# A change to a kernel

A Trainium2 kernel in Tile for eight cores. Each change is traced through the code before it is run; then its result is given, and at the end why.

## The inputs

From the reference program:

~~~python
kernel_name = 'mk_adj_preln_d2_adj_r2_2b9f6e'
~~~

The reference program's inputs, by name, type and shape, before any split over the cores:

~~~text
x: bfloat16 [3327, 256]
adj: bfloat16 [3327, 3327]
L0_gnn_W_sa: bfloat16 [256, 256]
L0_gnn_a_sa: bfloat16 [1, 512]
L0_gnn_W_gcnb: bfloat16 [256, 256]
L0_gnn_b_gcnb: bfloat16 [256]
L0_gnn_Wa: bfloat16 [1, 512]
L0_gnn_ba: bfloat16 [1]
L0_gnn_Wb: bfloat16 [1, 512]
L0_gnn_bb: bfloat16 [1]
L1_gnn_W: bfloat16 [256, 256]
L1_gnn_b: bfloat16 [256]
~~~

## The kernel

This version passes the check below.

~~~python
from concourse import mybir
import concourse.bass as bass
from concourse.masks import make_identity
BF = mybir.dt.bfloat16
F32 = mybir.dt.float32
U16 = mybir.dt.uint16
ALU = mybir.AluOpType
ACT = mybir.ActivationFunctionType
N = 3327
D = 256
R = 416
HX = 262
CH = [(0, 128), (128, 128), (256, 128), (384, 32)]
H1 = 256
W2 = R - H1
EPS = 1e-5
BIG = 32768.0
def input_shard_spec():
    return {}
def kernel(tc, ins, outs):
    with tc.sbuf_pool(name="sb", bufs=1) as sb, tc.psum_pool(name="ps", bufs=1) as ps, tc.manual_schedule():
        def group(name, w):
            return [sb.tile([128, 8, w], BF, name=f"{name}{c}", tag=f"{name}{c}") for c in range(3)] + [
                sb.tile([128, 2, w], BF, name=f"{name}3", tag=f"{name}3")]
        hg, h2g, og = group("hg", HX), group("h2g", D), group("og", D)
        with tc.collective(replica_groups=[list(range(8))], shared_outs=[t[:] for t in hg + h2g + og], sems=12) as cc:
            body(tc, ins, outs, sb, ps, cc, hg, h2g, og)
        out = outs[0]
        sp, act = tc.nc.sync, tc.nc.scalar
        for c in range(3):
            sp.dma_start(out=out[0:7 * R, :].rearrange("(r l) f -> l r f", l=R)[c * 128:(c + 1) * 128],
                         in_=og[c][:, 0:7, :])
            act.dma_start(out=out[2911 + c * 128:2911 + (c + 1) * 128, :], in_=og[c][:, 7, :])
        for r in range(8):
            o = r * R + 384 - (r == 7)
            act.dma_start(out=out[o:o + 32, :].rearrange("(t p) f -> p t f", t=2),
                          in_=og[3][r * 16:(r + 1) * 16, :, :])
def body(tc, ins, outs, sb, ps, cc, hg, h2g, og):
    nc = tc.nc
    x, adj = ins["x"], ins["adj"]
    pe, dve, act, pool, sp = nc.tensor, nc.vector, nc.scalar, nc.gpsimd, nc.sync
    def S(shape, dt, name, tag=None):
        return sb.tile(shape, dt, name=name, tag=tag or name)
    def P(shape, dt, tag, bufs=1):
        return ps.tile(shape, dt, name=f"p_{tag}", tag=tag, bufs=bufs)
    def TR(shape, dt=F32):
        return P(shape, dt, "tr", 3)
    pid = sp.partition_id()
    base = nc.s_assert_within(sp.snap(pid * R - (pid + 1) // 8), 0, N - R,
                               skip_runtime_bounds_check_because="pid is in range(8)")
    rows = S([12, 128], BF, "rows")
    act.dma_start(out=rows[0:4, :], in_=ins["L0_gnn_a_sa"][0, :].rearrange("(q p) -> q p", p=128))
    wsa = S([128, 2, D], BF, "wsa")
    act.dma_start(out=wsa[:], in_=ins["L0_gnn_W_sa"].rearrange("(k p) o -> p k o", p=128))
    act.dma_start(out=rows[4:8, :], in_=ins["L0_gnn_Wa"][0, :].rearrange("(q p) -> q p", p=128))
    act.dma_start(out=rows[8:12, :], in_=ins["L0_gnn_Wb"][0, :].rearrange("(q p) -> q p", p=128))
    dum = S([1, 1], F32, "dum")
    dve.memset(dum[:], 0.0)
    act.activation(dum[:], dum[:], ACT.Exp)
    xo = S([128, 4, D], BF, "xo")
    sp.dma_start(out=xo[:, 0:3, :], in_=x[bass.ds(base, 384), :].rearrange("(c p) f -> p c f", p=128))
    sp.dma_start(out=xo[:32, 3, :], in_=x[bass.ds(base + 384, 32), :])
    A = [S([104, 4, 832], BF, f"A{b}") for b in range(4)]
    for b in range(4):
        segs = [(0, 832 * b, 832)] if b < 3 else [(0, 2496, 416), (417, 2912, 415)]
        for o, s, n in segs:
            sp.dma_start(out=A[b][:, :, o:o + n],
                         in_=adj[bass.ds(base, R), s:s + n].rearrange("(c p) f -> p c f", p=104))
    wb = S([128, 2, 258], BF, "wb")
    sp.dma_start(out=wb[:, :, 0:D], in_=ins["L0_gnn_W_gcnb"].rearrange("(k p) o -> p k o", p=128))
    brow = S([1, 258], BF, "brow")
    sp.dma_start(out=brow[:, 0:D], in_=ins["L0_gnn_b_gcnb"][:].rearrange("(a f) -> a f", a=1))
    sp.dma_start(out=brow[:, D:D + 1], in_=ins["L0_gnn_ba"][:].rearrange("(a f) -> a f", a=1))
    sp.dma_start(out=brow[:, D + 1:D + 2], in_=ins["L0_gnn_bb"][:].rearrange("(a f) -> a f", a=1))
    w1 = S([128, 2, D], BF, "w1")
    sp.dma_start(out=w1[:], in_=ins["L1_gnn_W"].rearrange("(k p) o -> p k o", p=128))
    b1bc = S([128, D], BF, "b1bc")
    sp.dma_start(out=b1bc[:], in_=ins["L1_gnn_b"][:].partition_broadcast(128))
    ident = S([128, 128], BF, "ident")
    make_identity(nc, ident[:])
    identf = S([128, 128], F32, "identf")
    make_identity(nc, identf[:])
    ones = S([128, 1], BF, "ones")
    pool.memset(ones[:], 1.0)
    onesf = S([128, 1], F32, "onesf")
    pool.memset(onesf[:], 1.0)
    one_row = S([1, 128], BF, "one_row")
    pool.memset(one_row[:], 1.0)
    zrow = S([1, 512], BF, "zrow")
    pool.memset(zrow[:], 0.0)
    mhalf = S([128, 1], F32, "mhalf")
    pool.memset(mhalf[:], -0.5)
    hx = S([128, 4, HX], BF, "hx")
    pool.memset(hx[:, :, D:D + 2], 1.0)
    pool.memset(A[3][:, :, R:R + 1], 0.0)
    def zero_bank(t):
        pe.matmul(t, zrow[:, 0:128], zrow[:], start=True, stop=False, skip_group_check=True)
    rt = TR([128, 12], BF)
    pe.transpose(rt[:], rows[:], ident[:12, :12])
    rc = S([128, 12], BF, "rc")
    dve.tensor_copy(rc[:], rt[:])
    wT = S([128, 2, D], BF, "wT")
    wtp = TR([128, 2, D], BF)
    for oc in range(2):
        for k in range(2):
            pe.transpose(wtp[:, oc, k * 128:(k + 1) * 128], wsa[:, k, oc * 128:(oc + 1) * 128], ident[:])
    dve.tensor_copy(wT[:], wtp[:])
    abc = S([128, 4, 128], BF, "abc")
    dve.tensor_copy(abc[:], rc[:, 0:4].unsqueeze(2).to_broadcast([128, 4, 128]))
    vps = TR([128, 2, D])
    for s in range(2):
        for oc in range(2):
            pe.matmul(vps[:, s, :], abc[:, 2 * s + oc, :], wT[:, oc, :], start=(oc == 0), stop=(oc == 1))
    vbc = S([128, 2, D], F32, "vbc")
    act.copy(vbc[:], vps[:])
    dve.tensor_copy(wb[:, :, D], rc[:, 4:6])
    dve.tensor_copy(wb[:, :, D + 1], rc[:, 8:10])
    wg = S([128, 2, 2], BF, "wg")
    dve.tensor_copy(wg[:, :, 0], rc[:, 6:8])
    dve.tensor_copy(wg[:, :, 1], rc[:, 10:12])
    xn = S([128, 4, D], F32, "xn")
    scr = S([128, D], F32, "scr")
    st = S([128, 4, 6], F32, "st")
    mv = S([128, 4, 2], F32, "mv")
    rstd = S([128, 4], F32, "rstd")
    nmr = S([128, 4], F32, "nmr")
    sl = S([128, 4], F32, "sl")
    sr = S([128, 4], F32, "sr")
    ve = S([128, 4], F32, "ve")
    def norm_stats(c):
        n = CH[c][1]
        dve.bn_stats(st[:n, c, :], xo[:n, c, :])
        dve.bn_aggr(mv[:n, c, :], st[:n, c, :])
        dve.tensor_scalar(ve[:n, c:c + 1], mv[:n, c, 1:2], EPS, None, op0=ALU.add)
        pool.tensor_tensor(rstd[:n, c:c + 1], ve[:n, c:c + 1], mhalf[:n, :], op=ALU.pow)
    def norm_apply(c):
        n = CH[c][1]
        cs = slice(c, c + 1)
        dve.scalar_tensor_tensor(nmr[:n, cs], mv[:n, c, 0:1], -1.0, rstd[:n, cs], op0=ALU.mult, op1=ALU.mult)
        act.activation(hx[:n, c, 0:D], xo[:n, c, :], ACT.Relu, bias=nmr[:n, cs], scale=rstd[:n, cs])
        dve.tensor_scalar(xn[:n, c, :], xo[:n, c, :], rstd[:n, cs], nmr[:n, cs], op0=ALU.mult, op1=ALU.add)
        dve.scalar_tensor_tensor(scr[:n, :], xn[:n, c, :], 0.0, vbc[:n, 1, :], op0=ALU.max, op1=ALU.mult,
                                 accum_out=sr[:n, cs])
        dve.tensor_scalar(hx[:n, c, D + 2:D + 4].bitcast(F32), sr[:n, cs], -0.99, None, op0=ALU.mult)
        act.activation(hx[:n, c, D + 4:D + 6].bitcast(F32), sr[:n, cs], ACT.Exp, scale=-0.01)
    norm_stats(0)
    norm_stats(1)
    norm_apply(0)
    norm_stats(2)
    norm_apply(1)
    norm_stats(3)
    norm_apply(2)
    norm_apply(3)
    def bcast(cc, dst, src, c, sem):
        if c < 3:
            inc = cc.remote_dma_broadcast_einops(dst[c][:].bitcast(U16), src[:, c, :].bitcast(U16), remote_sem=sem,
                                                 repeat="R p f -> S p R f")
        else:
            inc = cc.remote_dma_broadcast_einops(dst[3][:].bitcast(U16).rearrange("p t f -> p (t f)"),
                                                 src[:32, 3, :].bitcast(U16),
                                                 remote_sem=sem, repeat="R (t p) f -> S (R p) (t f)",
                                                 sizes=dict(t=2))
        cc.wait_inc(sem, inc, acquire=[dst[c][:]])
    sems = cc.sems
    for c in range(4):
        bcast(cc, hg, hx, c, sems[c])
    prs = {}
    for b in range(4):
        for c in range(3):
            prs[(b, c)] = [(2 * b, c), (2 * b + 1, c)]
    prs[(None, 3)] = [(0, 3), (1, 3)]
    Ar = S([104, 4, 2, 8, 16], BF, "Ar")
    def gather_rem(b):
        src = A[b][:].rearrange("i c (r l) -> i c r l", l=R)
        for t in range(2):
            lo = 384 + 16 * t
            pool.tensor_copy(Ar[:, :, t, 2 * b:2 * b + 2, :], src[:, :, :, lo:lo + 16])
    adjT, mT = {}, {}
    def transp(key, eng):
        b, _ = key
        tp = TR([128, 2, 512], BF)
        for k, (r, c) in enumerate(prs[key]):
            for ci in range(4):
                if c < 3:
                    off = (r % 2) * R + c * 128
                    src = A[b][:, ci, off:off + 128]
                else:
                    src = Ar[:, ci, r, :, :].rearrange("i r l -> i (r l)")
                pe.transpose(tp[:, k, ci * 104:(ci + 1) * 104], src, ident[:104, :104])
        at = S([128, 2, R], BF, f"adjT{b}_{c}")
        if eng is act:
            act.copy(at[:], tp[:, :, 0:R])
        else:
            dve.tensor_copy(at[:], tp[:, :, 0:R])
        mt = S([128, 2, R], BF, f"mT{b}_{c}")
        dve.tensor_scalar(mt[:], at[:], 0.0, -BIG, op0=ALU.is_equal, op1=ALU.mult)
        adjT[key], mT[key] = at, mt
    cu = S([128, 4], F32, "cu")
    sln = S([128, R], F32, "sln")
    def left_scores():
        for c, (o, n) in enumerate(CH):
            dve.scalar_tensor_tensor(scr[:n, :], xn[:n, c, :], 0.0, vbc[:n, 0, :], op0=ALU.max, op1=ALU.mult,
                                     accum_out=sl[:n, c:c + 1])
        slp = TR([128, R])
        slb = S([128, 4, 128], F32, "slb")
        for c, (o, n) in enumerate(CH):
            dve.tensor_copy(slb[:n, c, :], sl[:n, c:c + 1].to_broadcast([n, 128]))
            pe.matmul(slp[:, o:o + n], slb[:n, c, :], identf[:n, :n], start=True, stop=True)
        act.mul(sln[:], slp[:], -0.99)
        for c, (o, n) in enumerate(CH):
            act.activation(cu[:n, c:c + 1], sl[:n, c:c + 1], ACT.Exp, scale=0.01)
    hT = S([128, 2, R], BF, "hT")
    def own_hT():
        tp = TR([128, 2, 512], BF)
        for d in range(2):
            for c, (o, n) in enumerate(CH):
                pe.transpose(tp[:, d, o:o + n], hx[:n, c, d * 128:(d + 1) * 128], ident[:n, :n])
        act.copy(hT[:], tp[:, :, 0:R])
    bank = {}
    for t in ("A1", "A2", "E2"):
        bank[t] = P([128, 512], F32, t)
        zero_bank(bank[t][:])
    for i in range(3):
        transp((0, i), act)
    left_scores()
    own_hT()
    engs = [act, dve, act, dve, act, act, dve, act, dve]
    i = 0
    for b in range(1, 4):
        for c in range(3):
            transp((b, c), engs[i])
            i += 1
    for b in range(4):
        gather_rem(b)
    transp((None, 3), act)
    seq = [(b, c) for c in range(3) for b in range(4)] + [(None, 3)]
    hv = [S([128, 8, 258], BF, f"hv{c}", f"A{c}") for c in range(3)] + [S([128, 2, 258], BF, "hv3")]
    A1 = bank["A1"][:].rearrange("p (d n) -> p d n", d=2)
    A2 = bank["A2"][:, 0:2 * W2].rearrange("p (d n) -> p d n", d=2)
    E1 = [P([128, 512], F32, f"E1{c}") for c in range(2)]
    E2 = bank["E2"][:, 0:2 * W2].rearrange("p (d n) -> p d n", d=2)
    T2 = bank["E2"][:, 2 * W2:3 * W2]
    e1, e2 = {}, {}
    def weights(s, lo, n, store):
        key = seq[s]
        w = sb.tile([128, 2, n], F32, name="w", tag=f"w{lo}", bufs=3)
        for k, (r, c) in enumerate(prs[key]):
            dve.scalar_tensor_tensor(w[:, k, :], sln[:, lo:lo + n], hg[c][:, r, D + 2:D + 4].bitcast(F32),
                                     mT[key][:, k, lo:lo + n], op0=ALU.add, op1=ALU.min)
        e = sb.tile([128, 2, n], BF, name="e", tag=f"e{lo}", bufs=6 if lo == 0 else 11)
        act.activation(e[:], w[:], ACT.Exp)
        store[s] = e
    def values(s):
        for r, c in prs[seq[s]]:
            pool.tensor_scalar(hv[c][:, r, :], hg[c][:, r, 0:258], hg[c][:, r, D + 4:D + 6].bitcast(F32), 1.0,
                               op0=ALU.mult, op1=ALU.mult)
    def agg_a(s, dst, lo, n):
        key = seq[s]
        for k, (r, c) in enumerate(prs[key]):
            for d in range(2):
                pe.matmul(dst[:, d, :], hg[c][:, r, d * 128:(d + 1) * 128], adjT[key][:, k, lo:lo + n],
                          start=False, stop=False, skip_group_check=True)
    def agg_e1(s):
        for k, (r, c) in enumerate(prs[seq[s]]):
            for i in range(2):
                pe.matmul(E1[i][:, 0:258], e1[s][:, k, i * 128:(i + 1) * 128], hv[c][:, r, :],
                          start=(s == 0 and k == 0), stop=(s == 12 and k == 1))
    def agg_e2(s):
        for k, (r, c) in enumerate(prs[seq[s]]):
            for d in range(2):
                pe.matmul(E2[:, d, :], hv[c][:, r, d * 128:(d + 1) * 128], e2[s][:, k, :],
                          start=False, stop=False, skip_group_check=True)
    def sum_e2(ss):
        g = 0
        for s in ss:
            for k, (r, c) in enumerate(prs[seq[s]]):
                pe.matmul(T2[32 * g:32 * g + 1, :], hv[c][:, r, D:D + 1], e2[s][:, k, :],
                          start=False, stop=False, skip_group_check=True, tile_position=(0, 32 * g))
                g += 1
    AT = S([128, 2, R], BF, "AT")
    x05 = S([128, 4, D], F32, "x05")
    t1 = S([128, 4, D], F32, "t1")
    g = S([128, 4, 2], F32, "g")
    ET = S([128, 2, R], BF, "ET")
    x1 = S([128, 4, D], F32, "x1")
    y = S([128, 4, D], F32, "y")
    h2 = S([128, 4, D], BF, "h2")
    st2 = S([128, 4, 6], F32, "st2")
    mv2 = S([128, 4, 2], F32, "mv2")
    ve2 = S([128, 4], F32, "ve2")
    rs2 = S([128, 4], F32, "rs2")
    nm2 = S([128, 4], F32, "nm2")
    ca = S([128, 4], F32, "ca")
    def gcn_branch(c):
        o, n = CH[c]
        xb = TR([128, 258])
        for d in range(2):
            pe.matmul(xb[:n, :], AT[:, d, o:o + n], wb[:, d, :], start=(d == 0), stop=False, skip_group_check=True)
        pe.matmul(xb[:n, :], one_row[:, :n], brow[:], start=False, stop=False, skip_group_check=True)
        for d in range(2):
            pe.matmul(xb[:n, D:D + 2], hT[:, d, o:o + n], wg[:, d, :], start=False, stop=(d == 1),
                      skip_group_check=True)
        act.activation(g[:n, c, :], xb[:n, D:D + 2], ACT.Tanh, scale=0.5)
        dve.tensor_scalar(g[:n, c, :], g[:n, c, :], 0.5, 0.5, op0=ALU.mult, op1=ALU.add)
        dve.tensor_scalar(t1[:n, c, :], xb[:n, 0:D], g[:n, c, 1:2], None, op0=ALU.mult)
    def gate(c, total):
        n = CH[c][1]
        cs = slice(c, c + 1)
        dve.scalar_tensor_tensor(ca[:n, cs], cu[:n, cs], EPS, total, op0=ALU.mult, op1=ALU.add)
        dve.reciprocal(ca[:n, cs], ca[:n, cs])
        dve.tensor_tensor(ca[:n, cs], g[:n, c, 0:1], ca[:n, cs], op=ALU.mult)
    def attn_branch(c):
        o, n = CH[c]
        cs = slice(c, c + 1)
        xa = TR([128, D])
        for d in range(2):
            pe.matmul(xa[:n, :], ET[:, d, o:o + n], wsa[:, d, :], start=(d == 0), stop=(d == 1))
        dve.scalar_tensor_tensor(y[:n, c, :], xa[:n, :], ca[:n, cs], t1[:n, c, :], op0=ALU.mult, op1=ALU.add)
        act.activation(y[:n, c, :], y[:n, c, :], ACT.Tanh, scale=0.5)
    def norm2(c):
        n = CH[c][1]
        cs = slice(c, c + 1)
        dve.scalar_tensor_tensor(x1[:n, c, :], y[:n, c, :], 0.5, x05[:n, c, :], op0=ALU.mult, op1=ALU.add)
        dve.bn_stats(st2[:n, c, :], x1[:n, c, :])
        dve.bn_aggr(mv2[:n, c, :], st2[:n, c, :])
        dve.tensor_scalar(ve2[:n, cs], mv2[:n, c, 1:2], EPS, None, op0=ALU.add)
        pool.tensor_tensor(rs2[:n, cs], ve2[:n, cs], mhalf[:n, :], op=ALU.pow)
    def norm2_apply(c):
        n = CH[c][1]
        cs = slice(c, c + 1)
        dve.scalar_tensor_tensor(nm2[:n, cs], mv2[:n, c, 0:1], -1.0, rs2[:n, cs], op0=ALU.mult, op1=ALU.mult)
        act.activation(h2[:n, c, :], x1[:n, c, :], ACT.Relu, bias=nm2[:n, cs], scale=rs2[:n, cs])
        bcast(cc, h2g, h2, c, sems[4 + c])
    LAG = 3
    n2 = 0
    for s in range(13 + LAG):
        if s < 13:
            weights(s, 0, H1, e1)
            values(s)
            agg_a(s, A1, 0, H1)
        if s == 12:
            act.copy(AT[:, :, 0:H1], A1)
        if s >= 4 and n2 < 9:
            weights(n2, H1, W2, e2)
            n2 += 1
        if s >= LAG:
            agg_e1(s - LAG)
    pool.tensor_scalar(x05[:, 0:2, :], xo[:, 0:2, :], 0.5, 1.0, op0=ALU.add, op1=ALU.mult)
    esb = S([128, 2, D], BF, "esb")
    act.copy(esb[:, 0, :], E1[0][:, 0:D])
    dve.tensor_copy(esb[:, 1, :], E1[1][:, 0:D])
    gcn_branch(0)
    gcn_branch(1)
    for c in range(2):
        gate(c, E1[c][:, D:D + 1])
    def a2e2(s):
        if s < 13:
            agg_a(s, A2, H1, W2)
        if s >= LAG:
            agg_e2(s - LAG)
            if (s - LAG) % 2 == 1:
                sum_e2([s - LAG - 1, s - LAG])
            elif s - LAG == 12:
                sum_e2([12])
    for s in range(2):
        a2e2(s)
    for c in range(2):
        tp = TR([128, 2, 128], BF)
        for d in range(2):
            pe.transpose(tp[:, d, :], esb[:, c, d * 128:(d + 1) * 128], ident[:])
        if c == 0:
            act.copy(ET[:, :, 0:128], tp[:])
        else:
            dve.tensor_copy(ET[:, :, 128:256], tp[:])
    for s in range(2, 5):
        a2e2(s)
    attn_branch(0)
    attn_branch(1)
    weights(9, H1, W2, e2)
    norm2(0)
    norm2(1)
    weights(10, H1, W2, e2)
    for s in range(5, 10):
        a2e2(s)
    norm2_apply(0)
    norm2_apply(1)
    pool.tensor_scalar(x05[:, 2:3, :], xo[:, 2:3, :], 0.5, 1.0, op0=ALU.add, op1=ALU.mult)
    pool.tensor_scalar(x05[:32, 3:4, :], xo[:32, 3:4, :], 0.5, 1.0, op0=ALU.add, op1=ALU.mult)
    weights(11, H1, W2, e2)
    weights(12, H1, W2, e2)
    for s in range(10, 13):
        a2e2(s)
    act.copy(AT[:, :, H1:R], A2)
    for s in range(13, 13 + LAG):
        a2e2(s)
    t2s = S([128, W2], F32, "t2s")
    act.copy(ET[:, :, H1:R], E2)
    dve.tensor_copy(t2s[:], T2)
    gcn_branch(2)
    gcn_branch(3)
    for c in (2, 3):
        o, n = CH[c]
        tcol = TR([128, 1])
        pe.matmul(tcol[:n, :], t2s[:, o - H1:o - H1 + n], onesf[:], start=True, stop=True)
        gate(c, tcol[:n, :])
    attn_branch(2)
    attn_branch(3)
    dp = TR([128, 512])
    zero_bank(dp[:])
    for q in range(0, 13, 2):
        gi = 0
        for s in seq[q:q + 2]:
            for k in range(2):
                pe.matmul(dp[32 * gi:32 * gi + 1, 0:R], ones[:], mT[s][:, k, :], start=False, stop=False,
                          skip_group_check=True, tile_position=(0, 32 * gi))
                gi += 1
    norm2(2)
    norm2(3)
    norm2_apply(2)
    norm2_apply(3)
    degr = S([128, R], F32, "degr")
    act.mul(degr[:], dp[:, 0:R], 1.0 / BIG)
    deg = S([128, 4], F32, "deg")
    dinv = S([128, 4], F32, "dinv")
    deg1 = S([128, 4], F32, "deg1")
    dg = S([128, 4, 128], BF, "dg")
    dcol = TR([128, 4])
    for c, (o, n) in enumerate(CH):
        pe.matmul(dcol[:n, c:c + 1], degr[:, o:o + n], onesf[:], start=True, stop=True)
    for c, (o, n) in enumerate(CH):
        cs = slice(c, c + 1)
        dve.tensor_scalar(deg[:n, cs], dcol[:n, cs], 26.0 * 128.0, 1.0, op0=ALU.add, op1=ALU.max)
        dve.reciprocal(dinv[:n, cs], deg[:n, cs])
        dve.tensor_scalar(deg1[:n, cs], deg[:n, cs], 1.0, None, op0=ALU.add)
        pool.tensor_scalar(dg[:n, c, :n], ident[:n, :n], deg1[:n, cs], 1.0, op0=ALU.mult, op1=ALU.mult)
    CT = S([128, 2, R], BF, "CT")
    ob = S([128, 4, D], BF, "ob")
    z = S([128, 4, D], F32, "z", "xn")
    HALF = [(0, H1), (H1, R)]
    C = [[P([128, 512], F32, t) for t in tt] for tt in (("A1", "E10"), ("E11", "A2"))]
    def agg2(hf, s, k, start=False, stop=False):
        lo, hi = HALF[hf]
        r, c = prs[seq[s]][k]
        for d in range(2):
            pe.matmul(C[hf][d][:, 0:hi - lo], h2g[c][:, r, d * 128:(d + 1) * 128], adjT[seq[s]][:, k, lo:hi],
                      start=start, stop=stop, skip_group_check=True)
    def own2(hf):
        lo, hi = HALF[hf]
        for c in (2 * hf, 2 * hf + 1):
            o, n = CH[c]
            for d in range(2):
                pe.matmul(C[hf][d][:, o - lo:o - lo + n], h2[:n, c, d * 128:(d + 1) * 128], dg[:n, c, :n],
                          start=False, stop=False, skip_group_check=True)
    for s in range(8):
        for k in range(2):
            for hf in range(2):
                agg2(hf, s, k, start=(s == 0 and k == 0))
    own2(0)
    own2(1)
    for hf, (lo, hi) in enumerate(HALF):
        for s in range(8, 13):
            for k in range(2):
                agg2(hf, s, k, stop=(s == 12))
        act.copy(CT[:, 0, lo:hi], C[hf][0][:, 0:hi - lo])
        dve.tensor_copy(CT[:, 1, lo:hi], C[hf][1][:, 0:hi - lo])
        if hf == 0:
            continue
        for c in range(4):
            o, n = CH[c]
            zp = TR([128, D])
            for d in range(2):
                pe.matmul(zp[:n, :], CT[:, d, o:o + n], w1[:, d, :], start=(d == 0), stop=(d == 1))
            dve.scalar_tensor_tensor(z[:n, c, :], zp[:n, :], dinv[:n, c:c + 1], b1bc[:n, :],
                                     op0=ALU.mult, op1=ALU.add)
            dve.scalar_tensor_tensor(ob[:n, c, :], z[:n, c, :], 0.0, x1[:n, c, :], op0=ALU.max, op1=ALU.add)
            bcast(cc, og, ob, c, sems[8 + c])
~~~

## The check

Each version is built for the chip and then run in the instruction-level simulator with its race detector on. The run must end, and the outputs must be finite and agree with the reference within bounds. A version can fail by a data race, a semaphore race, a deadlock, NaN or inf, wrong values, a read of memory that it has not written, or a refusal by the build. The simulator fills memory that was never written with NaN and refuses most reads of bytes that still belong to an earlier tile. Tile gives a tile its slot at its first write; tiles of one tag take their slots in the order in which the code first writes them, while other ready work may be reordered; a deadlock over slots is found when the kernel is built. The race detector takes semaphore waits and drains, with what follows from them, as order. Queue order serves between TensorE's matmuls and transposes, except in the row-tile case below; on another engine it does not order a compute instruction's write after an earlier compute instruction's read, whatever the distance. It also counts as data races, when nothing orders them, two engines on one PSUM bank and 32-partition quadrant, reads included; two matmuls from different row tiles of one tiling mode into one bank and quadrant; and two Pool instructions in which different Q7 cores both read or both write the same 16 partitions, the cores being counted from each operand's start partition. A wait on an engine's compute instruction covers its earlier compute instructions. Most reads of SBUF or PSUM bytes last written under another tensor's name are refused, padding included.

## Change 1, to the kernel above

~~~diff
--- before.py
+++ after.py
@@ -61,21 +61,27 @@
     sp.dma_start(out=xo[:, 0:3, :], in_=x[bass.ds(base, 384), :].rearrange("(c p) f -> p c f", p=128))
     sp.dma_start(out=xo[:32, 3, :], in_=x[bass.ds(base + 384, 32), :])
     A = [S([104, 4, 832], BF, f"A{b}") for b in range(4)]
-    for b in range(4):
+    pool.memset(A[3][:, :, R:R + 1], 0.0)
+    def load_adj(b):
         segs = [(0, 832 * b, 832)] if b < 3 else [(0, 2496, 416), (417, 2912, 415)]
         for o, s, n in segs:
             sp.dma_start(out=A[b][:, :, o:o + n],
                          in_=adj[bass.ds(base, R), s:s + n].rearrange("(c p) f -> p c f", p=104))
+    load_adj(0)
+    load_adj(1)
     wb = S([128, 2, 258], BF, "wb")
-    sp.dma_start(out=wb[:, :, 0:D], in_=ins["L0_gnn_W_gcnb"].rearrange("(k p) o -> p k o", p=128))
     brow = S([1, 258], BF, "brow")
-    sp.dma_start(out=brow[:, 0:D], in_=ins["L0_gnn_b_gcnb"][:].rearrange("(a f) -> a f", a=1))
-    sp.dma_start(out=brow[:, D:D + 1], in_=ins["L0_gnn_ba"][:].rearrange("(a f) -> a f", a=1))
-    sp.dma_start(out=brow[:, D + 1:D + 2], in_=ins["L0_gnn_bb"][:].rearrange("(a f) -> a f", a=1))
     w1 = S([128, 2, D], BF, "w1")
-    sp.dma_start(out=w1[:], in_=ins["L1_gnn_W"].rearrange("(k p) o -> p k o", p=128))
     b1bc = S([128, D], BF, "b1bc")
-    sp.dma_start(out=b1bc[:], in_=ins["L1_gnn_b"][:].partition_broadcast(128))
+    def late_loads():
+        load_adj(2)
+        load_adj(3)
+        sp.dma_start(out=wb[:, :, 0:D], in_=ins["L0_gnn_W_gcnb"].rearrange("(k p) o -> p k o", p=128))
+        sp.dma_start(out=brow[:, 0:D], in_=ins["L0_gnn_b_gcnb"][:].rearrange("(a f) -> a f", a=1))
+        sp.dma_start(out=brow[:, D:D + 1], in_=ins["L0_gnn_ba"][:].rearrange("(a f) -> a f", a=1))
+        sp.dma_start(out=brow[:, D + 1:D + 2], in_=ins["L0_gnn_bb"][:].rearrange("(a f) -> a f", a=1))
+        sp.dma_start(out=w1[:], in_=ins["L1_gnn_W"].rearrange("(k p) o -> p k o", p=128))
+        sp.dma_start(out=b1bc[:], in_=ins["L1_gnn_b"][:].partition_broadcast(128))
     ident = S([128, 128], BF, "ident")
     make_identity(nc, ident[:])
     identf = S([128, 128], F32, "identf")
@@ -92,7 +98,6 @@
     pool.memset(mhalf[:], -0.5)
     hx = S([128, 4, HX], BF, "hx")
     pool.memset(hx[:, :, D:D + 2], 1.0)
-    pool.memset(A[3][:, :, R:R + 1], 0.0)
     def zero_bank(t):
         pe.matmul(t, zrow[:, 0:128], zrow[:], start=True, stop=False, skip_group_check=True)
     rt = TR([128, 12], BF)
@@ -106,18 +111,13 @@
             pe.transpose(wtp[:, oc, k * 128:(k + 1) * 128], wsa[:, k, oc * 128:(oc + 1) * 128], ident[:])
     dve.tensor_copy(wT[:], wtp[:])
     abc = S([128, 4, 128], BF, "abc")
-    dve.tensor_copy(abc[:], rc[:, 0:4].unsqueeze(2).to_broadcast([128, 4, 128]))
+    act.copy(abc[:], rc[:, 0:4].unsqueeze(2).to_broadcast([128, 4, 128]))
     vps = TR([128, 2, D])
     for s in range(2):
         for oc in range(2):
             pe.matmul(vps[:, s, :], abc[:, 2 * s + oc, :], wT[:, oc, :], start=(oc == 0), stop=(oc == 1))
     vbc = S([128, 2, D], F32, "vbc")
     act.copy(vbc[:], vps[:])
-    dve.tensor_copy(wb[:, :, D], rc[:, 4:6])
-    dve.tensor_copy(wb[:, :, D + 1], rc[:, 8:10])
-    wg = S([128, 2, 2], BF, "wg")
-    dve.tensor_copy(wg[:, :, 0], rc[:, 6:8])
-    dve.tensor_copy(wg[:, :, 1], rc[:, 10:12])
     xn = S([128, 4, D], F32, "xn")
     scr = S([128, D], F32, "scr")
     st = S([128, 4, 6], F32, "st")
@@ -151,6 +151,11 @@
     norm_stats(3)
     norm_apply(2)
     norm_apply(3)
+    dve.tensor_copy(wb[:, :, D], rc[:, 4:6])
+    dve.tensor_copy(wb[:, :, D + 1], rc[:, 8:10])
+    wg = S([128, 2, 2], BF, "wg")
+    dve.tensor_copy(wg[:, :, 0], rc[:, 6:8])
+    dve.tensor_copy(wg[:, :, 1], rc[:, 10:12])
     def bcast(cc, dst, src, c, sem):
         if c < 3:
             inc = cc.remote_dma_broadcast_einops(dst[c][:].bitcast(U16), src[:, c, :].bitcast(U16), remote_sem=sem,
@@ -164,6 +169,9 @@
     sems = cc.sems
     for c in range(4):
         bcast(cc, hg, hx, c, sems[c])
+    after_sends = S([32, 2], BF, "after_sends")
+    sp.dma_start(out=after_sends[:], in_=hx[0:32, 3, D + 4:D + 6])
+    late_loads()
     prs = {}
     for b in range(4):
         for c in range(3):
@@ -220,21 +228,20 @@
     for t in ("A1", "A2", "E2"):
         bank[t] = P([128, 512], F32, t)
         zero_bank(bank[t][:])
-    for i in range(3):
-        transp((0, i), act)
+    seq = [(b, c) for b in range(4) for c in range(3)] + [(None, 3)]
+    evac = [act, act, act, dve, act, dve, act, dve, act, dve, act, dve, act]
+    def transp_step(p):
+        if p == 9:
+            for b in range(4):
+                gather_rem(b)
+        transp(seq[p], evac[p])
+    for p in range(3):
+        transp_step(p)
     left_scores()
     own_hT()
-    engs = [act, dve, act, dve, act, act, dve, act, dve]
-    i = 0
-    for b in range(1, 4):
-        for c in range(3):
-            transp((b, c), engs[i])
-            i += 1
-    for b in range(4):
-        gather_rem(b)
-    transp((None, 3), act)
-    seq = [(b, c) for c in range(3) for b in range(4)] + [(None, 3)]
-    hv = [S([128, 8, 258], BF, f"hv{c}", f"A{c}") for c in range(3)] + [S([128, 2, 258], BF, "hv3")]
+    for p in range(3, 6):
+        transp_step(p)
+    hv = [S([128, 8, 258], BF, f"hv{c}", f"A{c}" if c < 2 else None) for c in range(3)] + [S([128, 2, 258], BF, "hv3")]
     A1 = bank["A1"][:].rearrange("p (d n) -> p d n", d=2)
     A2 = bank["A2"][:, 0:2 * W2].rearrange("p (d n) -> p d n", d=2)
     E1 = [P([128, 512], F32, f"E1{c}") for c in range(2)]
@@ -243,11 +250,11 @@
     e1, e2 = {}, {}
     def weights(s, lo, n, store):
         key = seq[s]
-        w = sb.tile([128, 2, n], F32, name="w", tag=f"w{lo}", bufs=3)
+        w = sb.tile([128, 2, n], F32, name="w", tag=f"w{lo}", bufs=2)
         for k, (r, c) in enumerate(prs[key]):
             dve.scalar_tensor_tensor(w[:, k, :], sln[:, lo:lo + n], hg[c][:, r, D + 2:D + 4].bitcast(F32),
                                      mT[key][:, k, lo:lo + n], op0=ALU.add, op1=ALU.min)
-        e = sb.tile([128, 2, n], BF, name="e", tag=f"e{lo}", bufs=6 if lo == 0 else 11)
+        e = sb.tile([128, 2, n], BF, name="e", tag=f"e{lo}", bufs=6 if lo == 0 else 13)
         act.activation(e[:], w[:], ACT.Exp)
         store[s] = e
     def values(s):
@@ -334,13 +341,15 @@
     LAG = 3
     n2 = 0
     for s in range(13 + LAG):
+        if 3 <= s < 10:
+            transp_step(s + 3)
         if s < 13:
             weights(s, 0, H1, e1)
             values(s)
             agg_a(s, A1, 0, H1)
         if s == 12:
             act.copy(AT[:, :, 0:H1], A1)
-        if s >= 4 and n2 < 9:
+        if s >= 2 and n2 < 13:
             weights(n2, H1, W2, e2)
             n2 += 1
         if s >= LAG:
@@ -376,18 +385,14 @@
         a2e2(s)
     attn_branch(0)
     attn_branch(1)
-    weights(9, H1, W2, e2)
     norm2(0)
     norm2(1)
-    weights(10, H1, W2, e2)
     for s in range(5, 10):
         a2e2(s)
     norm2_apply(0)
     norm2_apply(1)
     pool.tensor_scalar(x05[:, 2:3, :], xo[:, 2:3, :], 0.5, 1.0, op0=ALU.add, op1=ALU.mult)
     pool.tensor_scalar(x05[:32, 3:4, :], xo[:32, 3:4, :], 0.5, 1.0, op0=ALU.add, op1=ALU.mult)
-    weights(11, H1, W2, e2)
-    weights(12, H1, W2, e2)
     for s in range(10, 13):
         a2e2(s)
     act.copy(AT[:, :, H1:R], A2)
@@ -438,11 +443,12 @@
     z = S([128, 4, D], F32, "z", "xn")
     HALF = [(0, H1), (H1, R)]
     C = [[P([128, 512], F32, t) for t in tt] for tt in (("A1", "E10"), ("E11", "A2"))]
+    seq2 = [(b, c) for c in range(3) for b in range(4)] + [(None, 3)]
     def agg2(hf, s, k, start=False, stop=False):
         lo, hi = HALF[hf]
-        r, c = prs[seq[s]][k]
-        for d in range(2):
-            pe.matmul(C[hf][d][:, 0:hi - lo], h2g[c][:, r, d * 128:(d + 1) * 128], adjT[seq[s]][:, k, lo:hi],
+        r, c = prs[seq2[s]][k]
+        for d in range(2):
+            pe.matmul(C[hf][d][:, 0:hi - lo], h2g[c][:, r, d * 128:(d + 1) * 128], adjT[seq2[s]][:, k, lo:hi],
                       start=start, stop=stop, skip_group_check=True)
     def own2(hf):
         lo, hi = HALF[hf]
~~~

### Trace

1. The hunks, in order.
 - `pool.memset(A[3][:, :, R:R + 1], 0.0)` moves up. Adjacency loads become `load_adj(b)`, 0 and 1 early. Loads 2 and 3 and those of `wb`, `brow`, `w1`, `b1bc` go to `late_loads`.
 - The `abc` broadcast copy moves from `dve` to `act`. The `wb` column copies and `wg` move behind the norms.
 - New `after_sends` [32, 2], a DMA out of `hx`, then `late_loads()`.
 - `seq` becomes b-major. `transp_step(p)` replaces the loop, with `gather_rem` for all b at p == 9.
 - Steps 0..5 run before the main loop and 6..12 inside it at s = 3..9.
 - `hv2` leaves tag `A2`; `hv0` and `hv1` keep `A0` and `A1`.
 - The `w` tags go from 3 bufs to 2, and `e256` goes from 11 to 13.
 - `weights(n2, H1, ...)` starts at s = 2 and runs for all 13; four later calls go.
 - `agg2` uses `seq2`, the old c-major order.

2. Moved memset and loads. `A[3]` column 416 is written by the memset, while the loads of b = 3 write 0..415 and 417..831. The bytes are disjoint, and all 832 columns have a writer. `wb` columns 0..255 come from the DMA, 256 and 257 from `dve`; `gcn_branch` reads both after the loop. Each late tile has its first read later than `late_loads()`, so nothing is read unwritten.

3. `abc` on ScalarE: it reads SBUF `rc`, stride 0 on the last dim, and writes bf16 to SBUF, with partitions in dim 0. The operand is legal. `rc` still precedes it through Tile's dependency on `rc`.

4. `after_sends` reads `hx[0:32, 3, 260:262]`, written for c = 3 by the `act.activation` with `ACT.Exp` on n = 32 partitions. Those are exactly the rows written, and `after_sends` is never read. No fault.

5. Does every main-loop trip have its transposed tiles? Before the loop p = 0..5 are made. At s = 3 the step makes p = 6, and at s = 9 it makes p = 12. `weights(s, 0, ...)` uses key p = s: s = 0 uses 0, s = 6 uses 6 (made at s = 3), s = 12 uses 12 (made at s = 9). The second use, n2 = s - 2, lags further. `agg_a` reads the same keys. The order is sound.

6. Tags `w` and `e`. Each `w` is read by the exp that directly follows it in `weights`, so 2 slots turn over. `e0` has 6 bufs: at s, `agg_e1(s - 3)` runs after `weights(s)`, so at most 4 are live. `e256` needs up to 13, since `agg_e2` comes after the loop, and has 13. With 11, the twelfth write would have come before any reader, so 13 is the necessary number.

7. Space per partition. `hv2` in its own slot adds 8 * 258 * 2 = 4128 bytes, and two more `e256` add 1280. Dropping one `w0` (2048) and one `w256` (1280) returns 3328. Growth is about 2 KiB. A rough sum of the large tiles gives about 193,400 bytes, against about 208 KiB usable according to the Trainium skill's SBUF page. Space closes with more than 15 KiB in hand.

8. `hv` slots: `f"A{c}" if c < 2 else None`. `hv[0]` takes the slot of `A[0]`, `hv[1]` that of `A[1]`, each with bufs = 1. Are all reads of `A[0]` and `A[1]` ahead of the first writes of `hv[0]` and `hv[1]`?
 - Transposes of b = 0 are p = 0..2, and of b = 1 are p = 3..5. All stand before the loop.
 - The other reader is `pool.tensor_copy(Ar[:, :, t, 2 * b:2 * b + 2, :], src[...])` in `gather_rem`, with `src = A[b][:]`. It is called for b in 0..3 under `if p == 9`.
 - p == 9 is reached by `transp_step(s + 3)` at s = 6.

9. First trips of the loop. At s = 0, `values(0)` has key (0, 0), prs [(0, 0), (1, 0)], so `pool.tensor_scalar(hv[0][:, 0, :], ...)` is the first write of `hv[0]`, and it asks for slot `A0`. At s = 1, key (0, 1) makes the first write of `hv[1]`, asking for slot `A1`. At s = 6 `gather_rem(0)` still reads `A[0]`, and `gather_rem(1)` reads `A[1]`.

10. What does the slot request wait for? The release of `A[0]` depends on all its accessors, the two gather copies of s = 6 included. Those copies are Pool instructions placed behind `values(0)` on the same Pool engine, six trips later. `values(0)` waits for the release; the release waits for the gather; the gather stands behind `values(0)`. That is a cycle.

11. Could reordering lift the gather ahead of `values(0)`? `gather_rem(0)` needs only loaded `A[0]` and the tile `Ar`, so a free scheduler could run it early. The kernel, however, is under `tc.manual_schedule()`, whose body is not printed; the name and the hand-interleaved order suggest that the written order is kept. With the written order there is no way out. In the earlier version, all four `gather_rem` calls stood before the loop, so the same tag reuse was harmless there.

12. Could the later read instead go through and meet foreign bytes? That would need `hv[0]` placed without waiting for the pending readers of `A[0]`. Releases cover every accessor, so the wait comes first and the stall precedes any bad read.

13. Remaining places. `seq2` names the same 13 keys as `seq`, so `agg2` finds each in `adjT`; its first eight trips cover c = 0 and 1, as in the old order. `sum_e2` uses row tiles at (0, 32g) with g up to 3 and pairs of s, independent of key order. The degree loop covers all 13 keys. `E1` starts at s = 0, k = 0 and stops at s = 12, k = 1. No further fault.

14. Weighing: one finding, the cycle between the first write of `hv[0]` (and likewise `hv[1]`) and the `gather_rem` read of its slot's earlier tile. It is certain if the written order holds, and the build would find it over slots before any simulation. The remaining doubt is whether the scheduler lets the gather overtake. The forecast is a deadlock.

Verdict before the run: it deadlocks (chance of passing: 10 in 100).

### Result

The version deadlocked.

~~~text
concourse.bass_interp.DeadlockException: Deadlock detected!
Tile hv0_374 (needed by I-399, InstTensorScalarPtr from kernel.py::262) is waiting for a slot of tag 'A0' of pool 'sb' (bufs=1); all of that tag's slots are held by A0_131.
If the tiles on a line above must be live at the same time, raise bufs= for their tag or give some of them another tag.
Core 0, ins I-400, InstTensorScalarPtr from kernel.py::262 deadlocked waiting for instruction I-399, InstTensorScalarPtr from kernel.py::262 to start in instruction I-400
Core 0, ins I-410, InstTensorScalarPtr from kernel.py::262 deadlocked waiting for instruction I-400, InstTensorScalarPtr from kernel.py::262 to start in instruction I-410
Core 0, ins I-461, InstMatmult from kernel.py::273 deadlocked waiting for instruction I-399, InstTensorScalarPtr from kernel.py::262 to complete in instruction I-461
Core 0, ins I-462, InstMatmult from kernel.py::273 deadlocked waiting for instruction I-399, InstTensorScalarPtr from kernel.py::262 to complete in instruction I-462
Core 0, ins I-462, InstMatmult from concourse/kernels/
~~~

## Trying a fix

Steps 8 to 10 found it: `hv0_374`, needed by I-399 (kernel.py::262, in `values`), wants tag `A0`, held by `A0_131`. The same slip awaits `hv[1]` on `A1`. Gathers 0 and 1 must precede the loop; 2 and 3 may stay. The message is cut at its last line.

~~~diff
--- before.py
+++ after.py
@@ -233,5 +233,5 @@
     def transp_step(p):
         if p == 9:
-            for b in range(4):
+            for b in range(2, 4):
                 gather_rem(b)
         transp(seq[p], evac[p])
@@ -242,4 +242,6 @@
     for p in range(3, 6):
         transp_step(p)
+    for b in range(2):
+        gather_rem(b)
     hv = [S([128, 8, 258], BF, f"hv{c}", f"A{c}" if c < 2 else None) for c in range(3)] + [S([128, 2, 258], BF, "hv3")]
     A1 = bank["A1"][:].rearrange("p (d n) -> p d n", d=2)
~~~

All readers of `A[0]` and `A[1]` now precede the first writes of `hv[0]` and `hv[1]`. The gathers of `A[2]` and `A[3]` stay at p == 9; neither slot is reused, and `Ar` is complete before p == 12 reads it. No tile or byte is added. A second fault hidden by the first, in the late loads or the space total, is the remaining risk, and a modest one. Chance of passing: 88 in 100.

The patched version produced NaN or inf.

~~~text
concourse.bass_interp.WorkerFailure: Worker process crashed during simulation: 4 (exit code 1)
Worker 4 raised bass_rust.NonfiniteError: hx_162 has 1 nan elements, 1.5625%
~~~

### A second try, on top of the first

The slot deadlock is gone; a second fault that it hid now shows. Worker 4 reports 1 NaN in `hx_162`, 1.5625%, which is 1 of 64 elements. The added DMA into `after_sends` reads `hx[0:32, 3, D + 4:D + 6]`, 32 x 2 = 64 bf16 elements. Those columns hold one fp32 per row, written by the Exp through `.bitcast(F32)`. Read as bf16, an fp32's low half is arbitrary mantissa bits, and one with all exponent bits set and a nonzero mantissa is a NaN. So the fp32 need not be bad, and one core can fail alone. Step 4 checked that the rows were written, not their dtype. The repair can read raw bits, as `bcast` does with U16; the DMA still reads those bytes and so stays behind the Exp. `values` and `weights` already bitcast their stat columns.

~~~diff
--- before.py
+++ after.py
@@ -171,5 +171,5 @@
         bcast(cc, hg, hx, c, sems[c])
     after_sends = S([32, 2], BF, "after_sends")
-    sp.dma_start(out=after_sends[:], in_=hx[0:32, 3, D + 4:D + 6])
+    sp.dma_start(out=after_sends[:].bitcast(U16), in_=hx[0:32, 3, D + 4:D + 6].bitcast(U16))
     late_loads()
     prs = {}
~~~

An integer view has no NaN pattern, and both sides are U16, so the DMA on `sp` stays a plain copy of the same 128 bytes with the same dependency on the Exp. Shapes and space stay as they were. The main loop, the second layer and the final values have not been shown clean by a run, so a third fault could still be hidden there; the trace found none. Chance of passing: 88 in 100.

The patched version passed the check.

The run confirms both hunks together, in the simulator and not on a chip. Moving gathers 0 and 1 cures the cycle and keeps the interleaving except for their later place. The U16 hunk was not run alone; it copies the same bytes, so it only satisfies the finiteness check. "Gathers 0 and 1 must precede the loop" is too strict: gather 0 need only precede `values(0)`, and gather 1 need only precede `values(1)`. The code shows no other place to mend.

## Why change 1 failed

The deciding rule comes from the message together with the code: with bufs=1, the first write of the new tile waits for every reader of the old one, so no such reader may stand behind that write in the same engine's fixed order. In the first kernel all four `gather_rem` calls stood before `values(0)`, which protected the shared tags.

The second fault has its own rule. The message names `hx`, and the change of view alone removes the error. From this it is inferred that the simulator checks a DMA's source for NaN in the dtype of its access pattern, so that fp32 bytes should be viewed as fp32 or as an integer. The first kernel had no such read: its sends view `hx` as U16. The added copy fails only for some values, and nothing reads `after_sends`; the U16 patch quiets the check and changes nothing that the program computes.

On a chip. The build stops while the instructions are being ordered, so no program exists and nothing reaches a chip.

The trace in hindsight. The forecast was right, by the right cause: steps 8 to 10 found it. Step 11 rested on `tc.manual_schedule()`, whose body is left out, and guessed that the written order is kept; the result settles that doubt for this cycle.

Step 4 ends in "No fault", which is false: it checked that the rows read into `after_sends` were written, but not that they hold fp32 values behind a bf16 view. Step 13's "No further fault" and step 14's "one finding" fall with it. The deadlock hid this until the first try.

Step 13 is also false where it calls the tiles of `sum_e2` at (0, 32g) row tiles. The second entry of `tile_position` is the column, which follows the output's start partition according to the Trainium skill's page "TensorE: Matmul & The Clock Gate", so these are column tiles, all at row 0. Neither fault turns on this. Step 7's total of about 193,400 bytes was given without its addends; its growth of about 2 KiB recounts as 2080 bytes (4128 + 1280 - 3328), without the small tile `after_sends`. The patched version adds no tile to it.

To carry over. When a change moves a read of a tile whose tag, with bufs=1, a later tile reuses, check that every reader of the old tile is still issued before the first write of the new one, above all when both run on the same engine in a fixed order. When a change adds a read of packed columns, check the dtype they were written in as well as that they were written.
